# Graph layer with layer norm: re-split table stores, carry setup moved ahead of the gather loop, and a re-timed normalisation tail shared by two engines

A Trainium2 kernel in raw Bass, reviewed for correctness before it was run.

## The reference

~~~python
import numpy as np
import jax
import jax.numpy as jnp
def _softmax(x, axis=-1):
    return jax.nn.softmax(x, axis=axis)
def _gelu(x):
    return jax.nn.gelu(x, approximate=True)
def _silu(x):
    return jax.nn.silu(x)
def _sigmoid(x):
    return jax.nn.sigmoid(x)
def _layernorm(x, axis=-1, eps=1e-05):
    m = jnp.mean(x, axis=axis, keepdims=True)
    v = jnp.var(x, axis=axis, keepdims=True)
    return (x - m) / jnp.sqrt(v + eps)
def _scatter_add(tgt, idx, src, axis=0):
    return tgt.at[idx].add(src)
def _segment_sum(src, seg, n):
    return jax.ops.segment_sum(src, seg, n)
kernel_name = 'mk_gnn_resnorm_d1_gnn_r8_a1ea8f'
def setup_inputs(seed: int=0):
    np.random.seed(seed)
    _w = jnp.asarray
    def _rec_inputs():
        import jax
        import jax.numpy as jnp
        _gk = jax.random.key(seed)
        x = -0.0003713 + 1 * jax.random.normal(jax.random.fold_in(_gk, 1), (6250, 256), jnp.float32)
        src = jax.random.randint(jax.random.fold_in(_gk, 2), (100000,), 0, 6250, jnp.int32)
        dst = jnp.minimum((6250 * jax.random.uniform(jax.random.fold_in(_gk, 3), (100000,)) ** 2.0).astype(jnp.int32), 49999)
        _o = jnp.argsort(dst, stable=True)
        src = src[_o]
        dst = dst[_o]
        return (x, src, dst)
    x, src, dst = _rec_inputs()
    def _L0_gnn_setup():
        import jax, jax.numpy as jnp
        import numpy as np
        N_NODES = 6250
        N_EDGES = 100000
        D_IN = 256
        D_HID = 256
        D_OUT = 256
        key = jax.random.key(seed)
        k_x, k_e, k_w1, k_wm = jax.random.split(key, 4)
        input_matrix = jax.random.normal(k_x, (N_NODES, D_IN), dtype=jnp.float32)
        adjacency_coo_matrix = jax.random.randint(k_e, (2, N_EDGES), 0, N_NODES, dtype=jnp.int32)
        fc_w = jax.random.normal(k_w1, (D_IN, D_HID), dtype=jnp.float32) * (1.0 / np.sqrt(D_IN))
        fc_b = jnp.zeros((D_HID,), dtype=jnp.float32)
        lim = np.sqrt(6.0 / (D_IN + D_HID + D_OUT)).astype(np.float32)
        weights_matrix = jax.random.uniform(k_wm, (D_IN + D_HID, D_OUT), dtype=jnp.float32, minval=-lim, maxval=lim)
        return {'input_matrix': input_matrix, 'adjacency_coo_matrix': adjacency_coo_matrix, 'fc_w': fc_w, 'fc_b': fc_b, 'weights_matrix': weights_matrix}
    _L0_gnn_all = _L0_gnn_setup()
    _L0_gnn_in = {k: v for k, v in _L0_gnn_all.items() if k in ('fc_w', 'fc_b', 'weights_matrix')}
    del _L0_gnn_all
    return {'x': x, 'src': src, 'dst': dst, 'L0_gnn_fc_w': _L0_gnn_in['fc_w'], 'L0_gnn_fc_b': _L0_gnn_in['fc_b'], 'L0_gnn_weights_matrix': _L0_gnn_in['weights_matrix']}
def reference(x, src, dst, L0_gnn_fc_w, L0_gnn_fc_b, L0_gnn_weights_matrix):
    import jax
    import jax.numpy as jnp
    def _L0_gnn_ref(input_matrix, adjacency_coo_matrix, fc_w, fc_b, weights_matrix):
        import jax, jax.numpy as jnp
        import numpy as np
        N_NODES = 6250
        N_EDGES = 100000
        D_IN = 256
        D_HID = 256
        D_OUT = 256
        n_nodes = input_matrix.shape[0]
        edge_src = adjacency_coo_matrix[0]
        edge_trg = adjacency_coo_matrix[1]
        neighbors = input_matrix[edge_trg]
        neighbors_repr = jax.nn.relu(neighbors @ fc_w + fc_b)
        aggregated = jax.ops.segment_max(neighbors_repr, edge_src, num_segments=n_nodes)
        aggregated = jnp.maximum(aggregated, 0.0)
        concat = jnp.concatenate([input_matrix, aggregated], axis=1)
        return concat @ weights_matrix
    edge_index = jnp.stack([src, dst])
    x = _layernorm(x + _L0_gnn_ref(x, edge_index, L0_gnn_fc_w, L0_gnn_fc_b, L0_gnn_weights_matrix), axis=-1)
    return x
_drawn_inputs = setup_inputs
def setup_inputs(seed=0):
    import zlib
    import numpy as np
    out = dict(_drawn_inputs(seed))
    spreads = {'L0_gnn_fc_b': (0.0, 0.1)}
    factors = {}
    for name, (base, spread) in spreads.items():
        noise = np.random.default_rng([zlib.crc32(name.encode()), seed]).standard_normal(out[name].shape)
        drawn = base * np.exp(spread * noise) if base else spread * noise
        out[name] = jnp.asarray(drawn.astype(out[name].dtype))
    for name, factor in factors.items():
        out[name] = (out[name] * factor).astype(out[name].dtype)
    return out
~~~

## The kernel before

This version passed the check below.

~~~python
from contextlib import ExitStack
import concourse.bass as bass
from concourse import mybir
ALU = mybir.AluOpType
ACT = mybir.ActivationFunctionType
F32 = mybir.dt.float32
BF16 = mybir.dt.bfloat16
I32 = mybir.dt.int32
P = 128
D = 256
DC = D // P
NODES = 6250
NP = 125
NT = NODES // NP
SPREAD = 112
EDGES = 100000
EC = EDGES // NP
LOGW = 10
W = 1 << LOGW
LOGN = LOGW + 7
HALF = W // 2
DST_BITS = 13
MARK = 0x20000000
PAD_KEY = float(2.0 ** 127)
SEG0 = MARK >> DST_BITS
LEAD = 64
ROUNDS = -(-EDGES // P)
HR = 17
BODIES = ROUNDS // (2 * HR)
GATHER_GROUPS = [range(0, 4), range(4, 8), range(8, 12), range(12, 15), range(15, HR)]
STORE_PARTS = [(0, 12), (12, HR)]
FIX0 = P * ROUNDS
ZERO_ROW = FIX0 + P
TABLE = ZERO_ROW + 1
ROUNDER = float(3 << 22)
HG = 5
GROUPS = NT // HG
LOOPED = 4
NORM_LAG = 8
EPS = 1e-5
C_ID, C_TRI, C_IOTA, C_SIGN, C_ROW, C_ONE = 0, P, 2 * P, 3 * P, 3 * P + 8, 4 * P
C_ALL = 5 * P
def build(nc, x, src, dst, fc_w, fc_b, wm, consts, out):
    assert NP * NT == NODES and NP * EC == EDGES and 2 * HR * BODIES == ROUNDS and EC <= W
    ctx = ExitStack()
    with ctx:
        def sb(name, shape, dt):
            return ctx.enter_context(nc.sbuf_tensor(name, shape, dt))
        def ps(name, shape):
            return ctx.enter_context(nc.psum_tensor(name, shape, F32))
        def sem(name):
            return ctx.enter_context(nc.semaphore(name))
        keys_dram = nc.dram_tensor("sorted_keys", [LEAD + P * W], F32).ap()
        h_dram = nc.dram_tensor("h_rows", [NODES, D], F32).ap()
        table = nc.dram_tensor("running_max", [TABLE, D], F32).ap()
        table_rounds = table[0:FIX0, :].rearrange("(p c) f -> p c f", c=ROUNDS)
        base = sb("base", [P, NT * D], F32)
        cst = sb("cst", [P, C_ALL], F32)
        w_cat = sb("w_cat", [P, DC, 2 * D], F32)
        w2 = sb("w2", [P, DC, D], F32)
        bias = sb("bias", [1, D], F32)
        xt = sb("xt", [P, 2, DC, P], F32)
        ring = sb("ring", [P, 2 * HR, D], F32)
        runmax = sb("runmax", [P, 2 * HR, D], F32)
        srt = sb("srt", [P, ROUNDS + 1], F32)
        seg = sb("seg", [P, ROUNDS + 1], I32)
        nbr = sb("nbr", [P, ROUNDS], I32)
        same = sb("same", [P, ROUNDS], F32)
        node_p = sb("node_p", [P, ROUNDS], BF16)
        node_i = sb("node_i", [P, ROUNDS], BF16)
        nbr_now = sb("nbr_now", [P, 2, HR], I32)
        same_now = sb("same_now", [P, 2, HR], F32)
        iota = sb("iota", [P, P], BF16)
        hot_p = sb("hot_p", [P, 2, HR, P], BF16)
        hot_i = sb("hot_i", [P, 2, HR, NT], BF16)
        col = sb("col", [P, 16], F32)
        first_at = sb("first_at", [P, 1], I32)
        node_at = sb("node_at", [P, NT], I32)
        stats = sb("stats", [P, 2, HG, 6], F32)
        mv = sb("mv", [P, 2, HG, 2], F32)
        std = sb("std", [P, NT], F32)
        rstd = sb("rstd", [P, NT], F32)
        shift = sb("shift", [P, NT], F32)
        eps = sb("eps", [P, 1], F32)
        flat = ring[:, :, :].rearrange("p a b -> p (a b)")
        keys = [flat[:, 0:W], flat[:, W:2 * W]]
        signed = flat[:, 2 * W:3 * W]
        upper = flat[:, 3 * W:3 * W + HALF]
        src_in = flat[:, 4 * W:4 * W + EC].bitcast(I32)
        dst_in = flat[:, 5 * W:5 * W + EC].bitcast(I32)
        key_bits = keys[1].bitcast(I32)
        flat_max = runmax[:, :, :].rearrange("p a b -> p (a b)")
        node_f = flat_max[:, 20 * D:20 * D + ROUNDS]
        node_t = flat_max[:, 24 * D:24 * D + ROUNDS]
        xg = [runmax[:, s * HG:(s + 1) * HG, :] for s in range(2)]
        hg = [runmax[:, (2 + s) * HG:(3 + s) * HG, :] for s in range(2)]
        first_rows = ring[:, 20, :]
        fix_rows = ring[:, 21, :]
        carry_t = flat[:, 22 * D:22 * D + 2 * (P + 1)].rearrange("p (c n) -> p c n", c=2)
        w_row = flat[:, 25 * D:25 * D + P]
        w_diag = flat[:, 26 * D:26 * D + P]
        cnt, incl, last, first, e_p, s_p, t_a, t_b = (
            flat[:, 27 * D + n * 64:27 * D + n * 64 + NT] for n in range(8))
        agg = [ring[:, s * HG:(s + 1) * HG, :] for s in range(2)]
        tp = ps("tp", [P, W])
        bp = ps("bp", [P, W])
        xt_ps = ps("xt_ps", [P, 2, 512])
        mm_ps = ps("mm_ps", [P, 2, 512])
        cnt_ps = tp[:, 0:NT]
        off_ps = tp[:, HALF:HALF + 1]
        z_ps = bp[:, 0:D]
        wrow_ps = bp[:, HALF:HALF + P]
        carry_ps = xt_ps[:, 0, 0:D]
        ident = cst[:, C_ID:C_ID + P]
        tri = cst[:, C_TRI:C_TRI + P]
        ones = cst[:, C_ONE:C_ONE + P]
        L_FIRST, CONT, WHOLE, CARRY_ON, OFF = range(5)
        s_edges = sem("edges_loaded")
        s_consts = sem("consts_loaded")
        s_weights = sem("weights_loaded")
        s_x = [sem(f"x_loaded_{s}") for s in range(2)]
        s_wcat = sem("w_cat_ready")
        s_xt_t = sem("x_transposed")
        s_xt_c = sem("xt_copied")
        s_mm = sem("h_product_done")
        s_h = sem("h_evacuated")
        s_h_st = [sem(f"h_stored_{s}") for s in range(2)]
        s_sort = sem("sort_steps")
        s_signed = sem("signed_pieces")
        s_tr = sem("sort_transposes")
        s_up = sem("upper_copied")
        s_keys_st = sem("keys_stored")
        s_lead = sem("lead_stored")
        s_srt = sem("sorted_loaded")
        s_dec = sem("decoded")
        s_pre = sem("vector_setup")
        s_staged = sem("halves_staged")
        s_pool = sem("pool_halves")
        s_rows = [[sem(f"rows_{h}_{g}") for g in range(len(GATHER_GROUPS))] for h in range(2)]
        s_acc = sem("rounds_done")
        s_tab = [sem(f"table_stored_{h}") for h in range(2)]
        s_hot = sem("onehots_ready")
        s_hot_free = sem("onehots_free")
        s_cnt = sem("count_steps")
        s_off = sem("offsets_ready")
        s_first = sem("first_rows_loaded")
        s_zt = sem("carry_transposes")
        s_fix = sem("fix_steps")
        s_fix_st = sem("fix_rows_stored")
        s_agg = [sem(f"agg_loaded_{j}") for j in range(2 * HG)]
        s_at = sem("agg_transposed")
        s_at_c = sem("agg_copied")
        s_y = sem("agg_product_done")
        s_sum = sem("y_summed")
        s_stat = sem("statistics_ready")
        s_seen = sem("statistics_seen")
        s_var = sem("variance_ready")
        s_std = sem("deviation_ready")
        s_rstd = sem("rstd_ready")
        s_scale = sem("scales_ready")
        s_norm = sem("tiles_normed")
        s_out = sem("out_stored")
        PARTS = (slice(0, SPREAD), slice(SPREAD, NP))
        x_tiles = x.rearrange("(p i) f -> p i f", i=NT)
        h_tiles = h_dram.rearrange("(p i) f -> p i f", i=NT)
        out_rows = out.rearrange("(p i) f -> p (i f)", i=NT)
        SETUP = 4
        IN_PART = LOGW * (LOGW + 1) // 2
        level_end = {LOGW: SETUP + IN_PART}
        for k in range(LOGW + 1, LOGN + 1):
            level_end[k] = level_end[k - 1] + k + 1
        SORTED = level_end[LOGN]
        held = {LOGW: IN_PART % 2}
        for k in range(LOGW + 1, LOGN + 1):
            held[k] = (held[k - 1] + k) % 2
        def turned_end(k):
            return level_end[k - 1] + (k - LOGW) + 1
        def turned_held(k):
            return (held[k - 1] + k - LOGW) % 2
        state = runmax[:, 2 * HR - 1, :]
        zeros_p, zeros_i = hot_p[:, 0, 0, :], hot_i[:, 0, 0, :]
        FIX_DONE = 6
        CNT_DONE = 19
        DECODED = 17
        block = ctx.enter_context(nc.Block())
        @block.sync
        def _(sp):
            sp.dma_start(src_in[0:NP, :], src.rearrange("(p c) -> p c", c=EC)).then_inc(s_edges, 16)
            sp.dma_start(dst_in[0:NP, :], dst.rearrange("(p c) -> p c", c=EC)).then_inc(s_edges, 16)
            sp.dma_start(cst[:, :], consts).then_inc(s_consts, 16)
            def load_x(g):
                for part in PARTS:
                    sp.dma_start(xg[g % 2][part, :, :], x_tiles[part, g * HG:(g + 1) * HG, :]).then_inc(s_x[g % 2], 16)
            load_x(0)
            sp.dma_start(w_cat[:, :, 0:D], fc_w.rearrange("(c p) n -> p c n", c=DC)).then_inc(s_weights, 16)
            sp.dma_start(w_cat[:, :, D:2 * D], wm[0:D, :].rearrange("(c p) n -> p c n", c=DC)).then_inc(s_weights, 16)
            sp.dma_start(w2[:, :, :], wm[D:2 * D, :].rearrange("(c p) n -> p c n", c=DC)).then_inc(s_weights, 16)
            sp.dma_start(bias[:, :], fc_b.rearrange("(a n) -> a n", a=1)).then_inc(s_weights, 16)
            load_x(1)
            sp.wait_ge(s_consts, 16)
            sp.dma_start(keys_dram[LEAD - 1:LEAD].rearrange("(a n) -> a n", a=1),
                         cst[0:1, C_IOTA:C_IOTA + 1]).then_inc(s_lead, 16)
            sp.wait_ge(s_acc, 1)
            for h in range(2):
                sp.dma_start(table[ZERO_ROW:ZERO_ROW + 1, h * P:(h + 1) * P], state[0:1, h * P:(h + 1) * P]).then_inc(s_tab[h], 16)
            for g in range(GROUPS):
                sp.wait_ge(s_h, 2 + HG * (g + 1))
                for part in PARTS:
                    sp.dma_start(h_tiles[part, g * HG:(g + 1) * HG, :], hg[g % 2][part, :, :]).then_inc(s_h_st[g % 2], 16)
                if g + 2 < GROUPS:
                    sp.wait_ge(s_xt_t, HG * (g + 1))
                    load_x(g + 2)
            sp.wait_ge(s_sort, SORTED)
            sp.dma_start(keys_dram[LEAD:LEAD + P * W].rearrange("(p c) -> p c", c=W), keys[held[LOGN]]).then_inc(s_keys_st, 16)
            sp.wait_ge(s_keys_st, 16)
            sp.wait_ge(s_lead, 16)
            chunks = keys_dram[LEAD - 1:LEAD - 1 + P * ROUNDS].rearrange("(p c) -> p c", c=ROUNDS)
            sp.dma_start(srt[:, 0:ROUNDS], chunks).then_inc(s_srt, 16)
            ends = keys_dram[LEAD - 1 + ROUNDS:LEAD - 1 + ROUNDS + P * ROUNDS].rearrange("(p c) -> p c", c=ROUNDS)
            sp.dma_start(srt[:, ROUNDS:ROUNDS + 1], ends[:, 0:1], allow_slow_non_contiguous=True).then_inc(s_srt, 16)
            with sp.Fori(0, BODIES) as i:
                for h in range(2):
                    for a, e in STORE_PARTS:
                        sp.wait_ge(s_acc, 1 + 2 * HR * i + HR * h + e)
                        sp.dma_start(table_rounds[:, bass.ds(2 * HR * i + HR * h + a, e - a), :],
                                     runmax[:, h * HR + a:h * HR + e, :]).then_inc(s_tab[h], 16)
            sp.wait_ge(s_fix, FIX_DONE)
            sp.dma_start(table[FIX0:FIX0 + P, :], fix_rows).then_inc(s_fix_st, 16)
            with sp.Fori(0, GROUPS) as g:
                sp.wait_ge(s_norm, g * HG + HG)
                for part in PARTS:
                    sp.dma_start(out_rows[part, bass.ds(g * HG * D, HG * D)],
                                 base[part, bass.ds(g * HG * D, HG * D)]).then_inc(s_out, 16)
            sp.wait_ge(s_out, 32 * GROUPS)
            for s in range(2):
                sp.wait_ge(s_h_st[s], 32 * (GROUPS // 2))
        @block.gpsimd
        def _(pool):
            pool.wait_ge(s_consts, 16)
            pool.wait_ge(s_weights, 64)
            for c in range(DC):
                diag = w_cat[:, c, D + c * P:D + (c + 1) * P]
                pool.tensor_tensor(diag, diag, ident, ALU.add)
            pool.tensor_copy(iota[:, :], cst[:, C_IOTA:C_IOTA + P])
            pool.memset(eps[:, :], EPS).then_inc(s_wcat, 1)
            for s in range(2):
                pool.wait_ge(s_h_st[s], 32 * (GROUPS // 2))
            with pool.Fori(0, BODIES) as i:
                for h in range(2):
                    pool.wait_ge(s_staged, 2 * i + h + 1)
                    pool.sem_inc(s_pool, 1)
                    for g, rounds in enumerate(GATHER_GROUPS):
                        for r in rounds:
                            pool.indirect_dma_start(
                                ring[:, h * HR + r, :], None, h_dram,
                                bass.IndirectOffsetOnAxis(ap=nbr_now[:, h, r:r + 1], axis=0)).then_inc(s_rows[h][g], 16)
            for h in range(2):
                pool.wait_ge(s_tab[h], 16 + 32 * BODIES)
            pool.indirect_dma_start(first_rows, None, table[0:FIX0, :],
                                    bass.IndirectOffsetOnAxis(ap=first_at[:, :], axis=0)).then_inc(s_first, 16)
            pool.wait_ge(s_cnt, CNT_DONE)
            pool.wait_ge(s_fix_st, 16)
            for t in range(NT):
                if t >= 2 * HG:
                    pool.wait_ge(s_at, t - 2 * HG + 1)
                pool.indirect_dma_start(agg[t // HG % 2][:, t % HG, :], None, table,
                                        bass.IndirectOffsetOnAxis(ap=node_at[:, t:t + 1], axis=0)).then_inc(s_agg[t % (2 * HG)], 16)
        def h_products(pe, g, s):
            def turn(j):
                slot = (s * HG + j) % 2
                if j == 0:
                    pe.wait_ge(s_x[s], 16 * (g - s) + 32)
                pe.wait_ge(s_xt_c, g * HG + j + 1)
                for c in range(DC):
                    ins = pe.transpose(xt_ps[:, slot, c * P:c * P + NP], xg[s][0:NP, j, c * P:(c + 1) * P],
                                       ident[0:NP, 0:NP])
                ins.then_inc(s_xt_t, 1)
            def product(j):
                slot = (s * HG + j) % 2
                pe.wait_ge(s_xt_c, g * HG + j + 3)
                pe.wait_ge(s_h, g * HG + j + 1)
                for c in range(DC):
                    pe.matmul(mm_ps[0:NP, slot, :], xt[:, slot, c, 0:NP], w_cat[:, c, :], start=(c == 0), stop=False,
                              skip_group_check=True)
                pe.matmul(mm_ps[0:NP, slot, 0:D], ones[0:1, 0:NP], bias[0:1, :], start=False, stop=True,
                          skip_group_check=True).then_inc(s_mm, 1)
            turn(0)
            for j in range(HG):
                if j + 1 < HG:
                    turn(j + 1)
                product(j)
        def copy_turned(act, turned, copied, n, slot):
            act.wait_ge(turned, n + 1)
            act.copy(xt[:, slot, :, 0:NP],
                     xt_ps[:, slot, 0:D].rearrange("p (c n) -> p c n", c=DC)[:, :, 0:NP]).then_inc(copied, 1)
        def h_evacuate(act, g, s):
            copy_turned(act, s_xt_t, s_xt_c, g * HG, s * HG % 2)
            for j in range(HG):
                slot = (s * HG + j) % 2
                if j + 1 < HG:
                    copy_turned(act, s_xt_t, s_xt_c, g * HG + j + 1, 1 - slot)
                act.wait_ge(s_mm, g * HG + j + 1)
                if j == 0 and not (isinstance(g, int) and g < 2):
                    act.wait_ge(s_h_st[s], 16 * (g - s))
                act.activation(hg[s][0:NP, j, :], mm_ps[0:NP, slot, 0:D], ACT.Relu)
                act.copy(base[0:NP, bass.ds((g * HG + j) * D, D)], mm_ps[0:NP, slot, D:2 * D]).then_inc(s_h, 1)
        def level_base(k, per_level):
            return per_level * (k - LOGW - 1)
        def pairs(buf, d):
            v = buf.rearrange("p (a two d) -> p a two d", two=2, d=d)
            return v[:, :, 0, :], v[:, :, 1, :]
        @block.tensor
        def _(pe):
            pe.wait_ge(s_wcat, 1)
            for s in range(2):
                h_products(pe, s, s)
            with pe.Fori(1, LOOPED // 2) as b:
                for s in range(2):
                    h_products(pe, 2 * b + s, s)
            for k in range(LOGW + 1, LOGN + 1):
                for b in range(W // P):
                    if b % 2 == 0:
                        pe.wait_ge(s_signed, level_base(k, 4) + b // 2 + 1)
                    ins = pe.transpose(tp[:, b * P:(b + 1) * P], signed[:, b * P:(b + 1) * P], ident)
                    if b % 4 == 3:
                        ins.then_inc(s_tr, 1)
                pe.wait_ge(s_sort, turned_end(k))
                for b in (4, 5, 6, 7, 0, 1, 2, 3):
                    ins = pe.transpose(bp[:, b * P:(b + 1) * P], keys[turned_held(k)][:, b * P:(b + 1) * P], ident)
                    if b % 4 == 3:
                        ins.then_inc(s_tr, 1)
                g = LOOPED + k - LOGW - 1
                if g < GROUPS:
                    h_products(pe, g, g % 2)
            pe.wait_ge(s_dec, DECODED)
            pe.matmul(cnt_ps, zeros_p, zeros_i, start=True, stop=False, skip_group_check=True).then_inc(s_hot_free, 2)
            with pe.Fori(0, BODIES) as i:
                for h in range(2):
                    pe.wait_ge(s_hot, 2 * i + h + 1)
                    for r in range(HR):
                        ins = pe.matmul(cnt_ps, hot_p[:, h, r, :], hot_i[:, h, r, :], start=False, stop=False,
                                        skip_group_check=True)
                    ins.then_inc(s_hot_free, 1)
            pe.wait_ge(s_fix, 1)
            pe.matmul(wrow_ps, ones, w_diag, start=True, stop=True).then_inc(s_zt, 1)
            pe.wait_ge(s_acc, 1 + ROUNDS)
            for c in range(DC):
                ins = pe.transpose(z_ps[:, c * P:(c + 1) * P], state[:, c * P:(c + 1) * P], ident)
            ins.then_inc(s_zt, 1)
            pe.wait_ge(s_fix, 5)
            for c in range(DC):
                ins = pe.transpose(carry_ps[:, c * P:(c + 1) * P], carry_t[:, c, 0:P], ident)
            ins.then_inc(s_zt, 1)
            pe.wait_ge(s_cnt, 2)
            pe.matmul(off_ps, tri, incl[:, NT - 1:NT], start=True, stop=True).then_inc(s_off, 1)
            def turn(g, s, j):
                slot = (s * HG + j) % 2
                pe.wait_ge(s_agg[s * HG + j], 8 * (g - s) + 16)
                pe.wait_ge(s_at_c, g * HG + j + 1)
                for c in range(DC):
                    ins = pe.transpose(xt_ps[:, slot, c * P:(c + 1) * P], agg[s][:, j, c * P:(c + 1) * P], ident)
                ins.then_inc(s_at, 1)
            def product(g, s, j):
                slot = (s * HG + j) % 2
                pe.wait_ge(s_at_c, g * HG + j + 3)
                pe.wait_ge(s_sum, g * HG + j + 1)
                for c in range(DC):
                    ins = pe.matmul(mm_ps[0:NP, slot, 0:D], xt[:, slot, c, 0:NP], w2[:, c, :],
                                    start=(c == 0), stop=(c == DC - 1))
                ins.then_inc(s_y, 1)
            pe.wait_ge(s_fix, FIX_DONE)
            with pe.Fori(0, GROUPS // 2) as b:
                for s in range(2):
                    g = 2 * b + s
                    turn(g, s, 0)
                    for j in range(HG):
                        if j + 1 < HG:
                            turn(g, s, j + 1)
                        product(g, s, j)
        @block.scalar
        def _(act):
            act.sem_inc(s_xt_c, 2)
            act.sem_inc(s_h, 2)
            act.sem_inc(s_at_c, 2)
            for s in range(2):
                h_evacuate(act, s, s)
            with act.Fori(1, LOOPED // 2) as b:
                for s in range(2):
                    h_evacuate(act, 2 * b + s, s)
            for k in range(LOGW + 1, LOGN + 1):
                act.wait_ge(s_sort, level_end[k - 1])
                for q in range(4):
                    cols = slice(q * W // 4, (q + 1) * W // 4)
                    act.mul(signed[:, cols], keys[held[k - 1]][:, cols],
                            cst[:, C_SIGN + k - LOGW:C_SIGN + k - LOGW + 1]).then_inc(s_signed, 1)
                for h in range(2):
                    act.wait_ge(s_tr, level_base(k, 4) + h + 1)
                    act.copy(upper[:, h * HALF // 2:(h + 1) * HALF // 2].rearrange("p (a d) -> p a d", d=1 << (k - LOGW - 1)),
                             pairs(tp[:, h * HALF:(h + 1) * HALF], 1 << (k - LOGW - 1))[1]).then_inc(s_up, 1)
                act.wait_ge(s_tr, level_base(k, 4) + 3)
                act.copy(upper, bp[:, HALF:W]).then_inc(s_up, 1)
                g = LOOPED + k - LOGW - 1
                if g < GROUPS:
                    h_evacuate(act, g, g % 2)
            def stage(h, t):
                act.copy(nbr_now[:, h, :], nbr[:, bass.ds(t, HR)])
                act.copy(same_now[:, h, :], same[:, bass.ds(t, HR)]).then_inc(s_staged, 1)
            act.wait_ge(s_dec, 5)
            for h in range(2):
                stage(h, h * HR)
            with act.Fori(0, BODIES - 1) as i:
                for h in range(2):
                    act.wait_ge(s_acc, 1 + 2 * HR * i + (h + 1) * HR)
                    stage(h, 2 * HR * (i + 1) + h * HR)
            def deviation(g, s):
                act.wait_ge(s_var, g + 1)
                act.activation(std[0:NP, bass.ds(g * HG, HG)], mv[0:NP, s, :, 1], ACT.Sqrt,
                               bias=eps[0:NP, :]).then_inc(s_std, 1)
            def normalise(n, scaled=None):
                if scaled is not None:
                    act.wait_ge(s_scale, scaled)
                y = base[0:NP, bass.ds(n * D, D)]
                act.activation(y, y, ACT.Identity, bias=shift[0:NP, bass.ds(n, 1)],
                               scale=rstd[0:NP, bass.ds(n, 1)]).then_inc(s_norm, 1)
            def tail_group(g, s, warm):
                for j in range(HG):
                    copy_turned(act, s_at, s_at_c, g * HG + j, (s * HG + j) % 2)
                    if j == 1 and warm > 0:
                        deviation(g - 1, 1 - s)
                    back = (NORM_LAG - j + HG - 1) // HG
                    if warm >= back:
                        normalise(g * HG + j - NORM_LAG, g - back + 1 if (j - NORM_LAG) % HG == 0 else None)
            tail_group(0, 0, 0)
            tail_group(1, 1, 1)
            with act.Fori(1, GROUPS // 2) as b:
                tail_group(2 * b, 0, 2)
                tail_group(2 * b + 1, 1, 2)
            deviation(GROUPS - 1, 1)
            for n in range(NT - NORM_LAG, NT):
                normalise(n, n // HG + 1 if n % HG == 0 else None)
        @block.vector
        def _(dve):
            dve.sem_inc(s_sum, 2)
            dve.memset(state, 0.0).then_inc(s_acc, 1)
            dve.memset(keys[1], PAD_KEY).then_inc(s_sort, 1)
            dve.wait_ge(s_sort, 1)
            dve.wait_ge(s_edges, 32)
            dve.tensor_scalar(key_bits[0:NP, 0:EC], src_in[0:NP, :], DST_BITS, MARK, ALU.logical_shift_left,
                              ALU.bitwise_or).then_inc(s_sort, 1)
            dve.wait_ge(s_sort, 2)
            dve.tensor_tensor(key_bits[0:NP, 0:EC], key_bits[0:NP, 0:EC], dst_in[0:NP, :], ALU.bitwise_or).then_inc(s_sort, 1)
            dve.wait_ge(s_sort, 3)
            dve.wait_ge(s_consts, 16)
            dve.tensor_scalar(keys[0], keys[1], cst[:, C_SIGN:C_SIGN + 1], None, ALU.mult).then_inc(s_sort, 1)
            steps = SETUP
            cur = 0
            def exchange(low, high, out_low, out_high):
                nonlocal steps
                dve.wait_ge(s_sort, steps)
                dve.tensor_tensor(out_low, low, high, ALU.min)
                dve.tensor_tensor(out_high, low, high, ALU.max).then_inc(s_sort, 1)
                steps += 1
            def columns_apart(d):
                nonlocal cur
                exchange(*pairs(keys[cur], d), *pairs(keys[1 - cur], d))
                cur = 1 - cur
            for k in range(1, LOGW + 1):
                d = 1 << (k - 1)
                low, high = pairs(keys[cur], d)
                out_low, out_high = pairs(keys[1 - cur], d)
                exchange(low, high[:, :, ::-1], out_low, out_high[:, :, ::-1])
                cur = 1 - cur
                for e in range(k - 2, -1, -1):
                    columns_apart(1 << e)
            for k in range(LOGW + 1, LOGN + 1):
                d = 1 << (k - LOGW - 1)
                for h in range(2):
                    dve.wait_ge(s_up, level_base(k, 3) + h + 1)
                    half = slice(h * HALF, (h + 1) * HALF)
                    exchange(pairs(tp[:, half], d)[0],
                             upper[:, h * HALF // 2:(h + 1) * HALF // 2].rearrange("p (a d) -> p a d", d=d),
                             *pairs(keys[1 - cur][:, half], d))
                cur = 1 - cur
                for e in range(k - LOGW - 2, -1, -1):
                    columns_apart(1 << e)
                dve.wait_ge(s_tr, level_base(k, 4) + 4)
                dve.wait_ge(s_up, level_base(k, 3) + 3)
                exchange(bp[:, 0:HALF], upper, keys[1 - cur][:, 0:HALF], keys[1 - cur][:, HALF:W])
                cur = 1 - cur
                for e in range(LOGW - 2, -1, -1):
                    columns_apart(1 << e)
            assert steps == SORTED and cur == held[LOGN]
            def linked(semaphore, start=0):
                count = start
                def link(ins):
                    nonlocal count
                    count += 1
                    ins.then_inc(semaphore, 1)
                    dve.wait_ge(semaphore, count)
                return link
            link = linked(s_dec)
            dve.wait_ge(s_srt, 32)
            bits = srt[:, :].bitcast(I32)
            link(dve.tensor_scalar(seg[:, :], bits, DST_BITS, None, ALU.logical_shift_right))
            link(dve.tensor_scalar(nbr[:, :], bits[:, 1:], (1 << DST_BITS) - 1, None, ALU.bitwise_and))
            link(dve.tensor_tensor(same[:, :], seg[:, 1:], seg[:, 0:ROUNDS], ALU.is_equal))
            link(dve.tensor_copy(col[:, CONT:CONT + 1], same[:, 0:1]))
            link(dve.memset(same[:, 0:1], 0.0))
            link(dve.tensor_scalar(node_f, seg[:, 1:], float(-SEG0), None, ALU.add))
            link(dve.tensor_scalar(node_t, node_f, 1.0 / NT, -(NT - 1) / (2.0 * NT), ALU.mult, ALU.add))
            link(dve.tensor_scalar(node_t, node_t, ROUNDER, None, ALU.add))
            link(dve.tensor_scalar(node_t, node_t, -ROUNDER, None, ALU.add))
            link(dve.tensor_copy(node_p[:, :], node_t))
            link(dve.scalar_tensor_tensor(out=node_i[:, :], in0=node_t, scalar=float(-NT), in1=node_f,
                                          op0=ALU.mult, op1=ALU.add))
            link(dve.tensor_scalar(node_t, node_f, node_f[:, 0:1], 0.0, ALU.is_equal, ALU.add,
                                   accum_out=col[:, L_FIRST:L_FIRST + 1]))
            link(dve.tensor_scalar(col[:, WHOLE:WHOLE + 1], col[:, L_FIRST:L_FIRST + 1], float(ROUNDS), None, ALU.is_equal))
            link(dve.tensor_tensor(col[:, CARRY_ON:CARRY_ON + 1], col[:, WHOLE:WHOLE + 1], col[:, CONT:CONT + 1], ALU.mult))
            link(dve.tensor_tensor(first_at[:, :], col[:, L_FIRST:L_FIRST + 1], cst[:, C_ROW:C_ROW + 1], ALU.add))
            link(dve.memset(hot_p[:, 0, 0, :], 0.0))
            link(dve.memset(hot_i[:, 0, 0, :], 0.0))
            dve.wait_ge(s_wcat, 1)
            with dve.Fori(0, BODIES) as i:
                for h in range(2):
                    t0 = 2 * HR * i + HR * h
                    dve.wait_ge(s_tab[h], 32 * i + 16)
                    for g, rounds in enumerate(GATHER_GROUPS):
                        if g == 2:
                            dve.wait_ge(s_hot_free, 2 * i + h + 1)
                            dve.tensor_tensor(hot_p[:, h, :, :], iota[:, :].unsqueeze(1).to_broadcast([P, HR, P]),
                                              node_p[:, bass.ds(t0, HR)].unsqueeze(2).to_broadcast([P, HR, P]), ALU.is_equal)
                            dve.tensor_tensor(hot_i[:, h, :, :], iota[:, 0:NT].unsqueeze(1).to_broadcast([P, HR, NT]),
                                              node_i[:, bass.ds(t0, HR)].unsqueeze(2).to_broadcast([P, HR, NT]),
                                              ALU.is_equal).then_inc(s_hot, 1)
                        dve.wait_ge(s_rows[h][g], 16 * len(rounds) * i + 16 * len(rounds))
                        for r in rounds:
                            dve.wait_ge(s_acc, t0 + r + 1)
                            slot = h * HR + r
                            dve.scalar_tensor_tensor(out=runmax[:, slot, :], in0=runmax[:, slot - 1 if slot else 2 * HR - 1, :],
                                                     scalar=same_now[:, h, r:r + 1], in1=ring[:, slot, :],
                                                     op0=ALU.mult, op1=ALU.max).then_inc(s_acc, 1)
            dve.wait_ge(s_acc, 1 + ROUNDS)
            fix = linked(s_fix)
            fix(dve.tensor_scalar(w_diag, ident, col[:, CARRY_ON:CARRY_ON + 1], None, ALU.mult))
            dve.wait_ge(s_zt, 1)
            fix(dve.tensor_copy(w_row, wrow_ps))
            fix(dve.memset(carry_t[:, :, 0:1], 0.0))
            dve.wait_ge(s_zt, 2)
            for c in range(DC):
                fix(dve.tensor_tensor_scan(carry_t[:, c, 1:P + 1], w_row, z_ps[:, c * P:(c + 1) * P], 0.0, ALU.mult, ALU.max))
            link = linked(s_cnt)
            dve.wait_ge(s_hot_free, 2 + 2 * BODIES)
            link(dve.tensor_copy(cnt, cnt_ps))
            link(dve.tensor_tensor_scan(incl, ones[:, 0:NT], cnt, 0.0, ALU.mult, ALU.add))
            dve.wait_ge(s_off, 1)
            link(dve.tensor_copy(col[:, OFF:OFF + 1], off_ps))
            link(dve.tensor_scalar(last, incl, col[:, OFF:OFF + 1], -1.0, ALU.add, ALU.add))
            link(dve.tensor_tensor(first, last, cnt, ALU.subtract))
            middle = (ROUNDS - 1) / 2.0
            link(dve.tensor_scalar(e_p, last, 1.0 / ROUNDS, -middle / ROUNDS, ALU.mult, ALU.add))
            link(dve.tensor_scalar(e_p, e_p, ROUNDER, None, ALU.add))
            link(dve.tensor_scalar(e_p, e_p, -ROUNDER, None, ALU.add))
            link(dve.tensor_scalar(s_p, first, 1.0 / ROUNDS, (1 - middle) / ROUNDS, ALU.mult, ALU.add))
            link(dve.tensor_scalar(s_p, s_p, ROUNDER, None, ALU.add))
            link(dve.tensor_scalar(s_p, s_p, -ROUNDER, None, ALU.add))
            link(dve.tensor_tensor(t_a, e_p, s_p, ALU.not_equal))
            link(dve.tensor_tensor(t_b, e_p, last, ALU.subtract))
            link(dve.scalar_tensor_tensor(out=t_b, in0=t_b, scalar=float(FIX0), in1=t_a, op0=ALU.add, op1=ALU.mult))
            link(dve.tensor_tensor(last, last, t_b, ALU.add))
            link(dve.tensor_scalar(t_a, cnt, 0.0, None, ALU.is_equal))
            link(dve.tensor_scalar(t_b, last, -1.0, float(ZERO_ROW), ALU.mult, ALU.add))
            link(dve.tensor_tensor(t_b, t_b, t_a, ALU.mult))
            link(dve.tensor_tensor(node_at[:, :], last, t_b, ALU.add))
            dve.wait_ge(s_zt, 3)
            dve.wait_ge(s_first, 16)
            dve.scalar_tensor_tensor(out=fix_rows, in0=carry_ps, scalar=col[:, CONT:CONT + 1], in1=first_rows,
                                     op0=ALU.mult, op1=ALU.max).then_inc(s_fix, 1)
            def scales(g, s):
                cols = bass.ds(g * HG, HG)
                dve.wait_ge(s_std, g + 1)
                dve.reciprocal(rstd[0:NP, cols], std[0:NP, cols]).then_inc(s_rstd, 1)
                dve.wait_ge(s_rstd, g + 1)
                dve.scalar_tensor_tensor(out=shift[0:NP, cols], in0=mv[0:NP, s, :, 0], scalar=-1.0,
                                         in1=rstd[0:NP, cols], op0=ALU.mult, op1=ALU.mult).then_inc(s_scale, 1)
            def tail_group(g, s, warm):
                def add(j):
                    n = g * HG + j
                    dve.wait_ge(s_y, n + 1)
                    y = base[0:NP, bass.ds(n * D, D)]
                    dve.tensor_tensor(y, mm_ps[0:NP, (s * HG + j) % 2, 0:D], y, ALU.add).then_inc(s_sum, 1)
                def statistics(j):
                    n = g * HG + j
                    dve.wait_ge(s_sum, n + 3)
                    dve.sem_inc(s_seen, 1)
                    dve.bn_stats(stats[0:NP, s, j, :], base[0:NP, bass.ds(n * D, D)]).then_inc(s_stat, 1)
                add(0)
                for j in range(HG):
                    if j + 1 < HG:
                        add(j + 1)
                    statistics(j)
                    if warm and j == 2:
                        scales(g - 1, 1 - s)
                dve.wait_ge(s_stat, g * HG + HG)
                dve.sem_inc(s_seen, 1)
                for j in range(HG):
                    ins = dve.bn_aggr(mv[0:NP, s, j, :], stats[0:NP, s, j, :])
                ins.then_inc(s_var, 1)
            tail_group(0, 0, False)
            tail_group(1, 1, True)
            with dve.Fori(1, GROUPS // 2) as b:
                tail_group(2 * b, 0, True)
                tail_group(2 * b + 1, 1, True)
            scales(GROUPS - 1, 1)
def kernel(x, src, dst, L0_gnn_fc_w, L0_gnn_fc_b, L0_gnn_weights_matrix):
    import numpy as np
    import concourse.bacc as bacc
    from concourse.bass_utils import run_bass_kernel_spmd
    p = np.arange(P)
    consts = np.zeros((P, C_ALL), np.float32)
    consts[:, C_ID:C_ID + P] = np.eye(P)
    consts[:, C_TRI:C_TRI + P] = p[:, None] < p[None, :]
    consts[:, C_IOTA:C_IOTA + P] = p[None, :]
    down = [(p >> n) & 1 for n in range(8)]
    for n in range(8):
        consts[:, C_SIGN + n] = 1 - 2 * (down[n] if n == 0 else down[n] ^ down[n - 1])
    consts[:, C_ROW] = p * ROUNDS - 1
    consts[:, C_ONE:C_ONE + P] = 1
    given = {"x": x, "src": src, "dst": dst, "fc_w": L0_gnn_fc_w, "fc_b": L0_gnn_fc_b,
             "wm": L0_gnn_weights_matrix, "consts": consts}
    nc = bacc.Bacc("TRN2", target_bir_lowering=False, num_devices=1)
    arrays, args = {}, []
    for name, a in given.items():
        a = np.ascontiguousarray(a)
        arrays[f"in_{name}"] = a
        args.append(nc.dram_tensor(f"in_{name}", a.shape, mybir.dt.from_np(a.dtype), kind="ExternalInput").ap())
    out = nc.dram_tensor("out_y", (NODES, D), F32, kind="ExternalOutput").ap()
    build(nc, *args, out)
    return run_bass_kernel_spmd(nc, [arrays], core_ids=[0]).results[0]["out_y"]
~~~

## The change

The change shortens the exposed ends of the gather loop and of the normalisation tail. Running-max rows are stored in three smaller parts per half, one-hots are built one gather group earlier, and the carry weights get their own SBUF tensors so that they can be prepared before the loop. In the tail, ScalarE normalises exactly two groups behind the aggregation. VectorE normalises the last five tiles itself, in parallel with ScalarE's remaining tiles.

~~~diff
--- before.py
+++ after.py
@@ -27,17 +27,17 @@
 ROUNDS = -(-EDGES // P)
 HR = 17
 BODIES = ROUNDS // (2 * HR)
 GATHER_GROUPS = [range(0, 4), range(4, 8), range(8, 12), range(12, 15), range(15, HR)]
-STORE_PARTS = [(0, 12), (12, HR)]
+STORE_PARTS = [(0, 8), (8, 14), (14, HR)]
 FIX0 = P * ROUNDS
 ZERO_ROW = FIX0 + P
 TABLE = ZERO_ROW + 1
 ROUNDER = float(3 << 22)
 HG = 5
 GROUPS = NT // HG
 LOOPED = 4
-NORM_LAG = 8
+NORM_LAG = 2 * HG
 EPS = 1e-5
 C_ID, C_TRI, C_IOTA, C_SIGN, C_ROW, C_ONE = 0, P, 2 * P, 3 * P, 3 * P + 8, 4 * P
 C_ALL = 5 * P
 def build(nc, x, src, dst, fc_w, fc_b, wm, consts, out):
@@ -81,8 +81,11 @@
         std = sb("std", [P, NT], F32)
         rstd = sb("rstd", [P, NT], F32)
         shift = sb("shift", [P, NT], F32)
         eps = sb("eps", [P, 1], F32)
+        w_diag = sb("w_diag", [P, P], F32)
+        w_row = sb("w_row", [P, P], F32)
+        carry_t = sb("carry_t", [P, DC, P + 1], F32)
         flat = ring[:, :, :].rearrange("p a b -> p (a b)")
         keys = [flat[:, 0:W], flat[:, W:2 * W]]
         signed = flat[:, 2 * W:3 * W]
         upper = flat[:, 3 * W:3 * W + HALF]
@@ -95,11 +98,8 @@
         xg = [runmax[:, s * HG:(s + 1) * HG, :] for s in range(2)]
         hg = [runmax[:, (2 + s) * HG:(3 + s) * HG, :] for s in range(2)]
         first_rows = ring[:, 20, :]
         fix_rows = ring[:, 21, :]
-        carry_t = flat[:, 22 * D:22 * D + 2 * (P + 1)].rearrange("p (c n) -> p c n", c=2)
-        w_row = flat[:, 25 * D:25 * D + P]
-        w_diag = flat[:, 26 * D:26 * D + P]
         cnt, incl, last, first, e_p, s_p, t_a, t_b = (
             flat[:, 27 * D + n * 64:27 * D + n * 64 + NT] for n in range(8))
         agg = [ring[:, s * HG:(s + 1) * HG, :] for s in range(2)]
         tp = ps("tp", [P, W])
@@ -254,9 +254,9 @@
                             pool.indirect_dma_start(
                                 ring[:, h * HR + r, :], None, h_dram,
                                 bass.IndirectOffsetOnAxis(ap=nbr_now[:, h, r:r + 1], axis=0)).then_inc(s_rows[h][g], 16)
             for h in range(2):
-                pool.wait_ge(s_tab[h], 16 + 32 * BODIES)
+                pool.wait_ge(s_tab[h], 16 + 16 * len(STORE_PARTS) * BODIES)
             pool.indirect_dma_start(first_rows, None, table[0:FIX0, :],
                                     bass.IndirectOffsetOnAxis(ap=first_at[:, :], axis=0)).then_inc(s_first, 16)
             pool.wait_ge(s_cnt, CNT_DONE)
             pool.wait_ge(s_fix_st, 16)
@@ -331,8 +331,10 @@
                         ins.then_inc(s_tr, 1)
                 g = LOOPED + k - LOGW - 1
                 if g < GROUPS:
                     h_products(pe, g, g % 2)
+            pe.wait_ge(s_fix, 1)
+            pe.matmul(wrow_ps, ones, w_diag[:, :], start=True, stop=True).then_inc(s_zt, 1)
             pe.wait_ge(s_dec, DECODED)
             pe.matmul(cnt_ps, zeros_p, zeros_i, start=True, stop=False, skip_group_check=True).then_inc(s_hot_free, 2)
             with pe.Fori(0, BODIES) as i:
                 for h in range(2):
@@ -340,10 +342,8 @@
                     for r in range(HR):
                         ins = pe.matmul(cnt_ps, hot_p[:, h, r, :], hot_i[:, h, r, :], start=False, stop=False,
                                         skip_group_check=True)
                     ins.then_inc(s_hot_free, 1)
-            pe.wait_ge(s_fix, 1)
-            pe.matmul(wrow_ps, ones, w_diag, start=True, stop=True).then_inc(s_zt, 1)
             pe.wait_ge(s_acc, 1 + ROUNDS)
             for c in range(DC):
                 ins = pe.transpose(z_ps[:, c * P:(c + 1) * P], state[:, c * P:(c + 1) * P], ident)
             ins.then_inc(s_zt, 1)
@@ -424,21 +424,21 @@
                                scale=rstd[0:NP, bass.ds(n, 1)]).then_inc(s_norm, 1)
             def tail_group(g, s, warm):
                 for j in range(HG):
                     copy_turned(act, s_at, s_at_c, g * HG + j, (s * HG + j) % 2)
-                    if j == 1 and warm > 0:
+                    if j == 2 and warm > 0:
                         deviation(g - 1, 1 - s)
-                    back = (NORM_LAG - j + HG - 1) // HG
-                    if warm >= back:
-                        normalise(g * HG + j - NORM_LAG, g - back + 1 if (j - NORM_LAG) % HG == 0 else None)
+                    if warm > 1:
+                        normalise(g * HG + j - NORM_LAG, g - 1 if j == 0 else None)
             tail_group(0, 0, 0)
             tail_group(1, 1, 1)
             with act.Fori(1, GROUPS // 2) as b:
                 tail_group(2 * b, 0, 2)
                 tail_group(2 * b + 1, 1, 2)
-            deviation(GROUPS - 1, 1)
-            for n in range(NT - NORM_LAG, NT):
-                normalise(n, n // HG + 1 if n % HG == 0 else None)
+            for n in range(NT - NORM_LAG, NT - HG):
+                if n == NT - HG - 2:
+                    deviation(GROUPS - 1, 1)
+                normalise(n, GROUPS - 1 if n == NT - NORM_LAG else None)
         @block.vector
         def _(dve):
             dve.sem_inc(s_sum, 2)
             dve.memset(state, 0.0).then_inc(s_acc, 1)
@@ -519,15 +519,20 @@
             link(dve.tensor_tensor(col[:, CARRY_ON:CARRY_ON + 1], col[:, WHOLE:WHOLE + 1], col[:, CONT:CONT + 1], ALU.mult))
             link(dve.tensor_tensor(first_at[:, :], col[:, L_FIRST:L_FIRST + 1], cst[:, C_ROW:C_ROW + 1], ALU.add))
             link(dve.memset(hot_p[:, 0, 0, :], 0.0))
             link(dve.memset(hot_i[:, 0, 0, :], 0.0))
+            fix = linked(s_fix)
+            fix(dve.tensor_scalar(w_diag[:, :], ident, col[:, CARRY_ON:CARRY_ON + 1], None, ALU.mult))
+            fix(dve.memset(carry_t[:, :, 0:1], 0.0))
+            dve.wait_ge(s_zt, 1)
+            fix(dve.tensor_copy(w_row[:, :], wrow_ps))
             dve.wait_ge(s_wcat, 1)
             with dve.Fori(0, BODIES) as i:
                 for h in range(2):
                     t0 = 2 * HR * i + HR * h
-                    dve.wait_ge(s_tab[h], 32 * i + 16)
+                    dve.wait_ge(s_tab[h], 16 * len(STORE_PARTS) * i + 16)
                     for g, rounds in enumerate(GATHER_GROUPS):
-                        if g == 2:
+                        if g == 1:
                             dve.wait_ge(s_hot_free, 2 * i + h + 1)
                             dve.tensor_tensor(hot_p[:, h, :, :], iota[:, :].unsqueeze(1).to_broadcast([P, HR, P]),
                                               node_p[:, bass.ds(t0, HR)].unsqueeze(2).to_broadcast([P, HR, P]), ALU.is_equal)
                             dve.tensor_tensor(hot_i[:, h, :, :], iota[:, 0:NT].unsqueeze(1).to_broadcast([P, HR, NT]),
@@ -539,17 +544,11 @@
                             slot = h * HR + r
                             dve.scalar_tensor_tensor(out=runmax[:, slot, :], in0=runmax[:, slot - 1 if slot else 2 * HR - 1, :],
                                                      scalar=same_now[:, h, r:r + 1], in1=ring[:, slot, :],
                                                      op0=ALU.mult, op1=ALU.max).then_inc(s_acc, 1)
-            dve.wait_ge(s_acc, 1 + ROUNDS)
-            fix = linked(s_fix)
-            fix(dve.tensor_scalar(w_diag, ident, col[:, CARRY_ON:CARRY_ON + 1], None, ALU.mult))
-            dve.wait_ge(s_zt, 1)
-            fix(dve.tensor_copy(w_row, wrow_ps))
-            fix(dve.memset(carry_t[:, :, 0:1], 0.0))
             dve.wait_ge(s_zt, 2)
             for c in range(DC):
-                fix(dve.tensor_tensor_scan(carry_t[:, c, 1:P + 1], w_row, z_ps[:, c * P:(c + 1) * P], 0.0, ALU.mult, ALU.max))
+                fix(dve.tensor_tensor_scan(carry_t[:, c, 1:P + 1], w_row[:, :], z_ps[:, c * P:(c + 1) * P], 0.0, ALU.mult, ALU.max))
             link = linked(s_cnt)
             dve.wait_ge(s_hot_free, 2 + 2 * BODIES)
             link(dve.tensor_copy(cnt, cnt_ps))
             link(dve.tensor_tensor_scan(incl, ones[:, 0:NT], cnt, 0.0, ALU.mult, ALU.add))
@@ -598,9 +597,9 @@
                 for j in range(HG):
                     if j + 1 < HG:
                         add(j + 1)
                     statistics(j)
-                    if warm and j == 2:
+                    if warm and j == 3:
                         scales(g - 1, 1 - s)
                 dve.wait_ge(s_stat, g * HG + HG)
                 dve.sem_inc(s_seen, 1)
                 for j in range(HG):
@@ -611,8 +610,12 @@
             with dve.Fori(1, GROUPS // 2) as b:
                 tail_group(2 * b, 0, True)
                 tail_group(2 * b + 1, 1, True)
             scales(GROUPS - 1, 1)
+            dve.wait_ge(s_scale, GROUPS)
+            for n in range(NT - HG, NT):
+                y = base[0:NP, n * D:(n + 1) * D]
+                dve.tensor_scalar(y, y, rstd[0:NP, n:n + 1], shift[0:NP, n:n + 1], ALU.mult, ALU.add).then_inc(s_norm, 1)
 def kernel(x, src, dst, L0_gnn_fc_w, L0_gnn_fc_b, L0_gnn_weights_matrix):
     import numpy as np
     import concourse.bacc as bacc
     from concourse.bass_utils import run_bass_kernel_spmd
~~~

## The check

The check is the build for the chip, then a run in the instruction-level simulator with its race detector on. The run must end, and the outputs must be finite and agree with the reference within bounds. The ways it can end:

A. it passes
B. a data race: two accesses to the same memory (SBUF, PSUM or DRAM) that nothing orders, a PSUM bank conflict among them
C. a semaphore race: a wait that different increments can meet, or an increment or clear that is not ordered with a wait and can change what the wait sees
D. deadlock or hang: instructions wait on each other for ever, whether the build finds the cycle, the simulator stops, or the run times out
E. NaN or inf turns up in an output or on the way
F. wrong values: finite, but they differ from the reference by more than the check allows
G. a read of memory that was never written or still holds another tile's data, or an access out of bounds
H. the build refuses the kernel: no space, an operand or instruction that the hardware rules do not allow, or a check of the builder such as low-precision accumulation
I. the chip stops the program with an error

## The review, before the run

**Table stores.** `STORE_PARTS` now has three parts, so each half adds 48 to `s_tab[h]` per body, after 16 for the zero row. VectorE waits `16 * len(STORE_PARTS) * i + 16`, and GpSimd waits 16 + 48·23 = 1120. Both match. Stores of body i are issued only after `s_acc` steps that VectorE makes after its own wait, so no later store can fill the count early. The thresholds e = 8, 14, 17 cover each stored slice. Safe.

**New buffers.** `w_diag`, `w_row` and `carry_t` add about 2 KiB per partition to a total near 164 KB, which fits. Removing their ring aliases is what lets them be written before the loop. Every byte read is written first: the memset covers column 0 of `carry_t` and the scans cover 1..128.

**Carry setup.** `s_fix` runs: 1 `w_diag`, 2 memset, 3 `w_row`, 4 and 5 scans, 6 `fix_rows`. TensorE waits for 1, 5 and `FIX_DONE` = 6, all correct. `s_zt` stays at wrow 1, z 2, carry 3. TensorE waits `s_fix` 1 before the zero matmul, and VectorE makes that increment without needing anything that TensorE issues after that wait, so there is no cycle.

`wrow_ps` is in the second bank of `bp`. ScalarE last read it in `act.copy(upper, bp[:, HALF:W])`, and VectorE waited on `s_up` for that copy before it reached `s_fix` 1. Safe.

**Dropped `s_acc` wait.** `dve.wait_ge(s_zt, 2)` replaces it. TensorE raises that count only after `s_acc` reaches 783, so the reuse of ring slots 27 and 28 by `cnt` and its neighbours stays ordered.

**One-hots at g == 1.** The `s_hot_free` wait of 2i+h+1 moves with the writes. It depends only on the zero matmul before the loop and on matmuls of earlier halves. Safe.

**Tail lag inside the loop.** ScalarE in group g normalises group g−2 after `s_scale` ≥ g−1. VectorE makes that increment in group g−1 at j = 3, after `deviation(g-2)`, which ScalarE runs in group g−1 at j = 2. The adds and products needed are all earlier, so there is no cycle. `mv` reuse is ordered through `s_std` and `s_scale`.

**Last tiles, numerics.** ScalarE covers tiles 0..44 and VectorE 45..49. `y * rstd + shift` is the same formula, with two fp32 [P,1] scalars. VectorE waits `s_scale` 10 before using them.

**Least trusted: `s_norm`.** Before, only ScalarE raised it, so a count of 45 meant tiles 0..44 in order. Now VectorE's final `dve.tensor_scalar(...).then_inc(s_norm, 1)` raises the same semaphore. SP still does `sp.wait_ge(s_norm, g * HG + HG)` and reads the count as a tile prefix.

ScalarE finishes 40, 41 and 42 (count 43), then runs `deviation(GROUPS - 1, 1)` at n = 43, and only then normalises 43 and 44. That deviation releases VectorE through `s_std`: a small reciprocal, a small multiply, then tiles 45, 46 and so on. Nothing orders VectorE's increments against ScalarE's last two.

SP's wait for 45 (g = 8) can therefore be met by 43 ScalarE increments plus VectorE's 45 and 46, or by 44 plus one. SP would then store tiles 40..44 while ScalarE still owes tile 44, or both 43 and 44.

The timing makes this likely as well as possible. The Trainium skill's VectorE: DVE Perf Modes page gives about 58 + 128 cycles for an fp32 SBUF `tensor_scalar` of 256 elements, near 0.2 µs. Its ScalarE: Activation LUTs page gives roughly 0.4 to 0.6 µs for a 256-element ACTIVATE with pointer operands.

Waits up to 40 are safe, because VectorE starts only after count 43. The wait for 50 needs every increment. Only the wait for 45 is ambiguous. A detector that tracks semaphores should report it there; otherwise the store of `base` against ScalarE's write appears as a data race.

Chances: A 9%, B 22%, C 63%, D 1%, E 1%, F 2%, G 1%, H 1%, I 0%.

Forecast: C

## The result

The version failed with a semaphore race.

~~~text
SemaphoreRace: SP (I-3054) waits for semaphore $164 tiles_normed >= 45, which can be met by Activation (I-1943) (incremented it to 41), Activation (I-1944) (incremented it to 42), Activation (I-1945) (incremented it to 43), Activation (I-1948) (incremented it to 44), Activation (I-1949) (incremented it to 45) and also by Activation (I-1943) (incremented it to 41), Activation (I-1944) (incremented it to 42), Activation (I-1945) (incremented it to 43), DVE (I-3025) (incremented it to 46), DVE (I-3026) (incremented it to 47), DVE (I-3027) (incremented it to 48), DVE (I-3028) (incremented it to 49), DVE (I-3029) (incremented it to 50): on hardware the wait may pass after either.
~~~

## The repair

A later version passed the same check. Against the failing version:

~~~diff
--- before.py
+++ after.py
@@ -159,6 +159,7 @@
         s_rstd = sem("rstd_ready")
         s_scale = sem("scales_ready")
         s_norm = sem("tiles_normed")
+        s_last = sem("last_group_normed")
         s_out = sem("out_stored")
         PARTS = (slice(0, SPREAD), slice(SPREAD, NP))
         x_tiles = x.rearrange("(p i) f -> p i f", i=NT)
@@ -226,11 +227,15 @@
                                      runmax[:, h * HR + a:h * HR + e, :]).then_inc(s_tab[h], 16)
             sp.wait_ge(s_fix, FIX_DONE)
             sp.dma_start(table[FIX0:FIX0 + P, :], fix_rows).then_inc(s_fix_st, 16)
-            with sp.Fori(0, GROUPS) as g:
-                sp.wait_ge(s_norm, g * HG + HG)
+            def store(g):
                 for part in PARTS:
                     sp.dma_start(out_rows[part, bass.ds(g * HG * D, HG * D)],
                                  base[part, bass.ds(g * HG * D, HG * D)]).then_inc(s_out, 16)
+            with sp.Fori(0, GROUPS - 1) as g:
+                sp.wait_ge(s_norm, g * HG + HG)
+                store(g)
+            sp.wait_ge(s_last, HG)
+            store(GROUPS - 1)
             sp.wait_ge(s_out, 32 * GROUPS)
             for s in range(2):
                 sp.wait_ge(s_h_st[s], 32 * (GROUPS // 2))
@@ -614,7 +619,7 @@
             dve.wait_ge(s_scale, GROUPS)
             for n in range(NT - HG, NT):
                 y = base[0:NP, n * D:(n + 1) * D]
-                dve.tensor_scalar(y, y, rstd[0:NP, n:n + 1], shift[0:NP, n:n + 1], ALU.mult, ALU.add).then_inc(s_norm, 1)
+                dve.tensor_scalar(y, y, rstd[0:NP, n:n + 1], shift[0:NP, n:n + 1], ALU.mult, ALU.add).then_inc(s_last, 1)
 def kernel(x, src, dst, L0_gnn_fc_w, L0_gnn_fc_b, L0_gnn_weights_matrix):
     import numpy as np
     import concourse.bacc as bacc
~~~

## Which parts matter

Each of these was run through the same check:

- only the part of the repair at lines 162 to 162 (from `s_out = sem("out_stored")`) of the failing version: failed with a semaphore race, as before
- only the part of the repair at lines 229 to 230 (from `with sp.Fori(0, GROUPS) as g:`) of the failing version: deadlocked ("DeadlockException: Deadlock detected! / simulate(): machine quiescent with 5 timeline(s) still parked — deadlock: /   core 0 I-199: parked on SemWait { wait: SyncWait { sync_type: semaphore, id: 165, ant_name: Some("out_stored"), wait_mode: sem_ge_imm, wait_value: Some(320), wait_reg: None }, receive_overhead_ns: 0 }")
- the repair without its part at lines 234 to 234 (from `sp.wait_ge(s_out, 32 * GROUPS)`) of the failing version: deadlocked ("DeadlockException: Deadlock detected! / simulate(): machine quiescent with 5 timeline(s) still parked — deadlock: /   core 0 I-199: parked on SemWait { wait: SyncWait { sync_type: semaphore, id: 166, ant_name: Some("out_stored"), wait_mode: sem_ge_imm, wait_value: Some(320), wait_reg: None }, receive_overhead_ns: 0 }")
- the repair without its part at lines 617 to 617 (from `dve.tensor_scalar(y, y, rstd[0:NP, n:n + 1], shift[0:NP, n:n + 1], ALU`) of the failing version: failed with a semaphore race, as before

## Why

**The fault.** The change lets two engines raise one counter that SP reads as a prefix of finished tiles. ScalarE's `normalise` ends in `.then_inc(s_norm, 1)`. It now covers tiles 0..44, since its last loop is `for n in range(NT - NORM_LAG, NT - HG):`. VectorE's new loop over tiles 45..49 ends in the same `.then_inc(s_norm, 1)`. SP kept `sp.wait_ge(s_norm, g * HG + HG)`, which below 50 stands for a prefix of tiles only while no later tile is counted early.

**The order of events.**
- After `with act.Fori(1, GROUPS // 2) as b:` the count stands at 40. ScalarE then normalises tiles 40, 41 and 42, which makes 43.
- At n = 43 = `NT - HG - 2` it runs `deviation(GROUPS - 1, 1)`, and only afterwards normalises tiles 43 and 44.
- That deviation raises `s_std`, which releases `scales(GROUPS - 1, 1)` on VectorE, and then `dve.wait_ge(s_scale, GROUPS)` and VectorE's five increments.
- VectorE's five are therefore ordered after ScalarE's 43rd, but nothing orders them against ScalarE's last two.

SP's trip g = 8 waits for 8·5 + 5 = 45. ScalarE's 44th and 45th increments can meet it, and so can 43 plus two of VectorE's, or 44 plus one. The message shows these two sets: Activation I-1943, I-1944, I-1945, I-1948, I-1949; or the first three of them and DVE I-3025 to I-3029. The gap between I-1945 and I-1948 is where the deviation stands in code order. The wait for 40 is unaffected, and the wait for 50 needs all increments, so only 45 is ambiguous.

**What the repair does.** It cures the fault.
- VectorE's line now raises `s_last`. `s_norm` is again raised by ScalarE alone, in tile order, up to 45.
- SP's loop becomes `sp.Fori(0, GROUPS - 1)`, whose largest wait is 45.
- The last group is stored behind `sp.wait_ge(s_last, HG)`, which only VectorE's five increments can meet.

The total on `s_out` stays 32·9 + 32 = 320.

**What the partial runs show.**
- The declaration of `s_last` alone: same race. It only supplies the name.
- All but the VectorE line: same race. Moving that increment is what removes the second way to 45. In that variant nothing raises `s_last`, so SP's later wait for it would also hang; the race was reported and the hang was not.
- The part at lines 229 to 230 alone, and the repair without its part at line 234: deadlock, for one reason. The first part turns the loop header into `def store(g):`; the other adds the loop and the calls. In code order the uncalled `store` comes first and `sp.wait_ge(s_out, 32 * GROUPS)` follows. SP waits there for 320, while the only increments of `s_out` sit in a function that nobody calls. No engine holds it up. Those deadlocks come from halving the edit and are not the original fault.

The VectorE line alone, with the declaration, is not run. By the code, SP's tenth trip would then wait for 50 on a semaphore that reaches 45.

**Not involved.** The repair leaves the three `STORE_PARTS`, the separate `w_diag`, `w_row` and `carry_t`, the earlier carry setup, the one-hots at `g == 1` and `NORM_LAG = 2 * HG` untouched, and the repaired version passes.

**Not settled.** Why the tool lists all five VectorE increments when two would suffice. Also whether the output of the failing version would have been right in the simulated run: its values 44 and 45 belong to ScalarE and 46 to 50 to VectorE, which reads as the harmless order.

## On a chip

Harm is possible: if even one of VectorE's increments lands before ScalarE's last, SP's wait for 45 passes while tile 44, and perhaps 43, is not yet normalised; SP can then store tiles 40..44 too early, and that group is not stored again. This rests on the code and on the Trainium skill's Trainium Architecture — The Big Picture, which says that the engines run in parallel and synchronise only through semaphores; no chip run is shown, so how often it would happen is open.

## The review in hindsight

The review named the cause, the semaphore, the ambiguous wait and the letter. The deciding step was to list who raises `s_norm` after the change and then to count: 43 ScalarE increments before the deviation, VectorE's increments released by it, and "Nothing orders VectorE's increments against ScalarE's last two." The tool's two sets are that same split. It also rightly cleared the waits for 40 and 50.

One step was weaker than it was put: "The timing makes this likely as well as possible". It compared the cost of a single VectorE normalise with that of a single ScalarE normalise. The path to VectorE's first increment also holds the wait on `s_std`, `dve.reciprocal`, the wait on `s_rstd`, the product into `shift` and the wait on `s_scale`; the review named the two small operations but gave them no time. The message gives ScalarE the values 44 and 45 and VectorE 46 to 50, which suggests that ScalarE finished first in the simulated run. The forecast did not need the timing claim, because a semaphore race turns on what is ordered and not on which side is quicker.

## What to carry to other kernels

When work is moved from one engine to another, list every instruction that raises the semaphore a consumer counts, and check whether each intermediate threshold can be met by a different mix of them. A count of n means "the first n are done" only if no increment beyond those n can land before one of them; otherwise give each producer its own semaphore, split the consumer's wait to match, and check the new waits in the same way. A simulated run whose values arrive in the harmless order does not make such a wait sound.
